# Scalar-engine schedule between batch tiles: where the next tile's early feature slots are copied, relative to the late lookups and batch evacuations

A Trainium2 kernel in raw Bass, reviewed for correctness before it was run.

## The reference

~~~python
import numpy as np
import jax
import jax.numpy as jnp
def _softmax(x, axis=-1):
    return jax.nn.softmax(x, axis=axis)
def _gelu(x):
    return jax.nn.gelu(x, approximate=True)
def _silu(x):
    return jax.nn.silu(x)
def _sigmoid(x):
    return jax.nn.sigmoid(x)
def _layernorm(x, axis=-1, eps=1e-05):
    m = jnp.mean(x, axis=axis, keepdims=True)
    v = jnp.var(x, axis=axis, keepdims=True)
    return (x - m) / jnp.sqrt(v + eps)
def _scatter_add(tgt, idx, src, axis=0):
    return tgt.at[idx].add(src)
def _segment_sum(src, seg, n):
    return jax.ops.segment_sum(src, seg, n)
kernel_name = 'mk_dlrm_tower_d1_rec_r8_af06ba'
def setup_inputs(seed: int=0):
    np.random.seed(seed)
    _w = jnp.asarray
    def _rec_inputs():
        import jax
        import jax.numpy as jnp
        _tk = jax.random.key(seed)
        ids = jnp.stack([jax.random.randint(jax.random.fold_in(_tk, 200 + f), (512,), 0, v, jnp.int32) for f, v in enumerate([12500, 12500, 1000, 1000, 12500, 1000, 1000, 125000, 1250, 1000, 1000, 1250, 1000, 1000, 1250, 1000, 12500, 12500, 1000, 1000, 12500, 12500, 1250, 12500, 1250, 1000])], axis=1)
        tbl_0 = 0.05 * jax.random.normal(jax.random.fold_in(_tk, 500 + 0), (12500, 128), jnp.float32)
        tbl_1 = 0.05 * jax.random.normal(jax.random.fold_in(_tk, 500 + 1), (12500, 128), jnp.float32)
        tbl_2 = 0.05 * jax.random.normal(jax.random.fold_in(_tk, 500 + 2), (1000, 128), jnp.float32)
        tbl_3 = 0.05 * jax.random.normal(jax.random.fold_in(_tk, 500 + 3), (1000, 128), jnp.float32)
        tbl_4 = 0.05 * jax.random.normal(jax.random.fold_in(_tk, 500 + 4), (12500, 128), jnp.float32)
        tbl_5 = 0.05 * jax.random.normal(jax.random.fold_in(_tk, 500 + 5), (1000, 128), jnp.float32)
        tbl_6 = 0.05 * jax.random.normal(jax.random.fold_in(_tk, 500 + 6), (1000, 128), jnp.float32)
        tbl_7 = 0.05 * jax.random.normal(jax.random.fold_in(_tk, 500 + 7), (125000, 128), jnp.float32)
        tbl_8 = 0.05 * jax.random.normal(jax.random.fold_in(_tk, 500 + 8), (1250, 128), jnp.float32)
        tbl_9 = 0.05 * jax.random.normal(jax.random.fold_in(_tk, 500 + 9), (1000, 128), jnp.float32)
        tbl_10 = 0.05 * jax.random.normal(jax.random.fold_in(_tk, 500 + 10), (1000, 128), jnp.float32)
        tbl_11 = 0.05 * jax.random.normal(jax.random.fold_in(_tk, 500 + 11), (1250, 128), jnp.float32)
        tbl_12 = 0.05 * jax.random.normal(jax.random.fold_in(_tk, 500 + 12), (1000, 128), jnp.float32)
        tbl_13 = 0.05 * jax.random.normal(jax.random.fold_in(_tk, 500 + 13), (1000, 128), jnp.float32)
        tbl_14 = 0.05 * jax.random.normal(jax.random.fold_in(_tk, 500 + 14), (1250, 128), jnp.float32)
        tbl_15 = 0.05 * jax.random.normal(jax.random.fold_in(_tk, 500 + 15), (1000, 128), jnp.float32)
        tbl_16 = 0.05 * jax.random.normal(jax.random.fold_in(_tk, 500 + 16), (12500, 128), jnp.float32)
        tbl_17 = 0.05 * jax.random.normal(jax.random.fold_in(_tk, 500 + 17), (12500, 128), jnp.float32)
        tbl_18 = 0.05 * jax.random.normal(jax.random.fold_in(_tk, 500 + 18), (1000, 128), jnp.float32)
        tbl_19 = 0.05 * jax.random.normal(jax.random.fold_in(_tk, 500 + 19), (1000, 128), jnp.float32)
        tbl_20 = 0.05 * jax.random.normal(jax.random.fold_in(_tk, 500 + 20), (12500, 128), jnp.float32)
        tbl_21 = 0.05 * jax.random.normal(jax.random.fold_in(_tk, 500 + 21), (12500, 128), jnp.float32)
        tbl_22 = 0.05 * jax.random.normal(jax.random.fold_in(_tk, 500 + 22), (1250, 128), jnp.float32)
        tbl_23 = 0.05 * jax.random.normal(jax.random.fold_in(_tk, 500 + 23), (12500, 128), jnp.float32)
        tbl_24 = 0.05 * jax.random.normal(jax.random.fold_in(_tk, 500 + 24), (1250, 128), jnp.float32)
        tbl_25 = 0.05 * jax.random.normal(jax.random.fold_in(_tk, 500 + 25), (1000, 128), jnp.float32)
        _rk = jax.random.fold_in(_tk, 7)
        r_dense_features = -0.000520686 + 1.00062 * jax.random.normal(jax.random.fold_in(_rk, 101), (512, 128), jnp.float32)
        W_top1 = 0.0405887 * jax.random.normal(jax.random.fold_in(_tk, 801), (607, 512), jnp.float32)
        W_top2 = 0.0441942 * jax.random.normal(jax.random.fold_in(_tk, 802), (512, 256), jnp.float32)
        W_top3 = 0.0625 * jax.random.normal(jax.random.fold_in(_tk, 803), (256, 1), jnp.float32)
        b_top1 = jnp.zeros((512,), jnp.float32)
        b_top2 = jnp.zeros((256,), jnp.float32)
        return (r_dense_features, ids, tbl_0, tbl_1, tbl_2, tbl_3, tbl_4, tbl_5, tbl_6, tbl_7, tbl_8, tbl_9, tbl_10, tbl_11, tbl_12, tbl_13, tbl_14, tbl_15, tbl_16, tbl_17, tbl_18, tbl_19, tbl_20, tbl_21, tbl_22, tbl_23, tbl_24, tbl_25, W_top1, b_top1, W_top2, b_top2, W_top3)
    r_dense_features, ids, tbl_0, tbl_1, tbl_2, tbl_3, tbl_4, tbl_5, tbl_6, tbl_7, tbl_8, tbl_9, tbl_10, tbl_11, tbl_12, tbl_13, tbl_14, tbl_15, tbl_16, tbl_17, tbl_18, tbl_19, tbl_20, tbl_21, tbl_22, tbl_23, tbl_24, tbl_25, W_top1, b_top1, W_top2, b_top2, W_top3 = _rec_inputs()
    def _L0_rec_setup():
        import jax, jax.numpy as jnp
        import numpy as np
        B, F, D = (2048, 26, 128)
        key = jax.random.key(seed)
        k1, k2 = jax.random.split(key)
        dense_features = jax.random.normal(k1, (B, D), dtype=jnp.float32)
        sparse_values = jax.random.normal(k2, (B, F, D), dtype=jnp.float32)
        return {'dense_features': dense_features, 'sparse_values': sparse_values}
    _L0_rec_all = _L0_rec_setup()
    _L0_rec_in = {k: v for k, v in _L0_rec_all.items() if k in ()}
    del _L0_rec_all
    return {'r_dense_features': r_dense_features, 'ids': ids, 'tbl_0': tbl_0, 'tbl_1': tbl_1, 'tbl_2': tbl_2, 'tbl_3': tbl_3, 'tbl_4': tbl_4, 'tbl_5': tbl_5, 'tbl_6': tbl_6, 'tbl_7': tbl_7, 'tbl_8': tbl_8, 'tbl_9': tbl_9, 'tbl_10': tbl_10, 'tbl_11': tbl_11, 'tbl_12': tbl_12, 'tbl_13': tbl_13, 'tbl_14': tbl_14, 'tbl_15': tbl_15, 'tbl_16': tbl_16, 'tbl_17': tbl_17, 'tbl_18': tbl_18, 'tbl_19': tbl_19, 'tbl_20': tbl_20, 'tbl_21': tbl_21, 'tbl_22': tbl_22, 'tbl_23': tbl_23, 'tbl_24': tbl_24, 'tbl_25': tbl_25, 'W_top1': W_top1, 'b_top1': b_top1, 'W_top2': W_top2, 'b_top2': b_top2, 'W_top3': W_top3}
def reference(r_dense_features, ids, tbl_0, tbl_1, tbl_2, tbl_3, tbl_4, tbl_5, tbl_6, tbl_7, tbl_8, tbl_9, tbl_10, tbl_11, tbl_12, tbl_13, tbl_14, tbl_15, tbl_16, tbl_17, tbl_18, tbl_19, tbl_20, tbl_21, tbl_22, tbl_23, tbl_24, tbl_25, W_top1, b_top1, W_top2, b_top2, W_top3):
    import jax
    import jax.numpy as jnp
    def _L0_rec_ref(dense_features, sparse_values):
        import jax, jax.numpy as jnp
        import numpy as np
        B, F, D = (2048, 26, 128)
        sd = jnp.einsum('bfd,bd->bf', sparse_values, dense_features)
        ss = jnp.einsum('bfd,bgd->bfg', sparse_values, sparse_values)
        iu, ju = jnp.triu_indices(F, k=1)
        pairs = ss[:, iu, ju]
        return jnp.concatenate([dense_features, sd, pairs], axis=1)
    e = jnp.stack([tbl_0[ids[:, 0]], tbl_1[ids[:, 1]], tbl_2[ids[:, 2]], tbl_3[ids[:, 3]], tbl_4[ids[:, 4]], tbl_5[ids[:, 5]], tbl_6[ids[:, 6]], tbl_7[ids[:, 7]], tbl_8[ids[:, 8]], tbl_9[ids[:, 9]], tbl_10[ids[:, 10]], tbl_11[ids[:, 11]], tbl_12[ids[:, 12]], tbl_13[ids[:, 13]], tbl_14[ids[:, 14]], tbl_15[ids[:, 15]], tbl_16[ids[:, 16]], tbl_17[ids[:, 17]], tbl_18[ids[:, 18]], tbl_19[ids[:, 19]], tbl_20[ids[:, 20]], tbl_21[ids[:, 21]], tbl_22[ids[:, 22]], tbl_23[ids[:, 23]], tbl_24[ids[:, 24]], tbl_25[ids[:, 25]]], axis=1)
    z = _L0_rec_ref(r_dense_features, e)
    z = z.reshape(z.shape[0], -1)
    h = jnp.concatenate([z, r_dense_features], axis=1)
    h = jnp.maximum(h @ W_top1 + b_top1, 0.0)
    h = jnp.maximum(h @ W_top2 + b_top2, 0.0)
    y = h @ W_top3
    return y
_drawn_inputs = setup_inputs
def setup_inputs(seed=0):
    import zlib
    import numpy as np
    out = dict(_drawn_inputs(seed))
    spreads = {'b_top1': (0.0, 0.1), 'b_top2': (0.0, 0.1)}
    factors = {}
    for name, (base, spread) in spreads.items():
        noise = np.random.default_rng([zlib.crc32(name.encode()), seed]).standard_normal(out[name].shape)
        drawn = base * np.exp(spread * noise) if base else spread * noise
        out[name] = jnp.asarray(drawn.astype(out[name].dtype))
    for name, factor in factors.items():
        out[name] = (out[name] * factor).astype(out[name].dtype)
    return out
~~~

## The kernel before

This version passed the check below.

~~~python
from contextlib import ExitStack
import concourse.bass as bass
from concourse import mybir
F32 = mybir.dt.float32
F32R = mybir.dt.float32r
I32 = mybir.dt.int32
ALU = mybir.AluOpType
ACT = mybir.ActivationFunctionType
P = 128
SLOTS = 27
PAD = 32
SPG = P // PAD
GROUPS = P // SPG
BATCH = 4
BANK = 512
GPB = 4
UNIT = 2 * GPB
SPAN = SLOTS // 2 + 1
PAIRS = SLOTS * (SLOTS - 1) // 2
PAIR_TILES = [(a, min(a + P, PAIRS)) for a in range(0, PAIRS, P)]
EARLY = 5
LATE = 3
LATE_FROM = 2
LATE_AT = ((0, 1), (0, 3), (1, 1))
LOOKUPS = EARLY + LATE
RING = 3
HOTS = 3
LOADED = 5
AHEAD = ((1, 1, 1, 1, 2), (1, 1, 1, 1, 1), (1, 1, 1, 1, 1))
WARM = 26
SPLIT_BEFORE = EARLY + 2
BEHIND = 1
GAP_CHUNKS = (4, 4)
def look_rows(vocabulary):
    return max(n for n in range(1, P + 1) if vocabulary % n == 0)
def pair_rows(dense_dim, order):
    def row(a, b):
        return dense_dim + a * (SLOTS - 1) - a * (a - 1) // 2 + b - a - 1
    feature = [0] + [f + 1 for f in order]
    rows = []
    for k in range(1, SPAN + 1):
        for c in range(SLOTS - 1):
            rows.append(row(*sorted(feature[s] for s in divmod(c * SLOTS + c + k, SLOTS))))
    return rows[:PAIRS]
def looked_slots(t):
    return EARLY if t < LATE_FROM else LOOKUPS
def dlrm_tower(nc, dense, ids, look_ids, tables, w_dense_a, w_pairs, w_dense_b, w2, columns, out):
    B, D = dense.shape
    L, T = LOOKUPS, len(tables)
    F = T - EARLY
    TILES = B // P
    N1, N2 = w2.shape
    C1, C2 = N1 // P, N2 // P
    LP = look_rows(tables[0].shape[0])
    LC = tables[0].shape[0] // LP
    BATCHES = [[range(a, min(a + BATCH, T)) for a in range(looked_slots(t), T, BATCH)] for t in range(TILES)]
    UNITS = GROUPS // UNIT
    assert D == P and T == SLOTS - 1
    def batches_before(t, j=0):
        return sum(len(b) for b in BATCHES[:t]) + j
    with ExitStack() as ctx:
        def sb(name, shape, dt=F32):
            return ctx.enter_context(nc.sbuf_tensor(name, shape, dt))
        def psum(name, shape):
            return ctx.enter_context(nc.psum_tensor(name, shape, F32))
        def sem(name):
            return ctx.enter_context(nc.semaphore(name))
        ids_sb = sb("ids_sb", [P, TILES, T], I32)
        look_ids_sb = sb("look_ids_sb", [P, L, B], I32)
        look_sb = sb("look_sb", [LP, LOADED, LC, D])
        row_of = sb("row_of", [LP, LC])
        look_hi = sb("look_hi", [LP, RING, LC, D], F32R)
        look_lo = sb("look_lo", [LP, RING, LC, D], F32R)
        minus_row = sb("minus_row", [LP, LC])
        distance = sb("distance", [LP, B])
        one_hot = sb("one_hot", [LP, HOTS, LC, B], F32R)
        dense_sb = sb("dense_sb", [P, TILES, D])
        early = sb("early", [P, 1 + L, B])
        rows = sb("rows", [P, 2, F, D])
        feats = sb("feats", [P, GROUPS, SPG, PAD])
        gram_sb = sb("gram_sb", [P, SLOTS, GROUPS])
        dots_pad = sb("dots_pad", [P, SLOTS + 1, PAD])
        dots = sb("dots", [P, (SLOTS + 1) * SLOTS])
        pairs = sb("pairs", [P, SPAN * (SLOTS - 1)])
        pairs_t = sb("pairs_t", [P, len(PAIR_TILES), P])
        h1 = sb("h1", [P, C1, P])
        h2 = sb("h2", [P, C2, P])
        y = sb("y", [1, B])
        ident = sb("ident", [P, P])
        wd_sb = sb("wd_sb", [P, 2, N1])
        wd_sum = sb("wd_sum", [P, N1])
        wp_sb = sb("wp_sb", [P, len(PAIR_TILES), N1])
        w2_sb = sb("w2_sb", [P, C1, N2])
        columns_sb = sb("columns_sb", [P, C1 + 2 * C2])
        b1_sb, b2_sb, w3_sb = (columns_sb[:, a:b] for a, b in ((0, C1), (C1, C1 + C2), (C1 + C2, C1 + 2 * C2)))
        turn_ps = psum("turn_ps", [P, 2, BATCH, P])
        gram_ps = psum("gram_ps", [P, 2 * UNIT // GPB, BANK])
        pair_ps = psum("pair_ps", [P, BANK])
        look_ps = psum("look_ps", [P, BANK])
        def h1_ps(c):
            return gram_ps[:, c, 0:P]
        def h2_ps(m):
            return (pair_ps if m == 0 else look_ps)[:, 0:P]
        assert C1 == 2 * UNIT // GPB and C2 == 2
        y_ps = pair_ps[0:1, P:2 * P]
        ids_loaded = sem("ids_loaded")
        look_ids_loaded = [sem(f"look_ids_loaded_{i}") for i in range(L)]
        dense_loaded = sem("dense_loaded")
        look_loaded = [sem(f"look_loaded_{i}") for i in range(L)]
        columns_loaded = sem("columns_loaded")
        dense_weights_loaded = sem("dense_weights_loaded")
        wd_summed = sem("wd_summed")
        weights_loaded = sem("weights_loaded")
        gathered = [sem(f"gathered_{f}") for f in range(F)]
        zeroed = sem("zeroed")
        ident_made = sem("ident_made")
        rows_numbered = sem("rows_numbered")
        rows_negated = sem("rows_negated")
        pads_zeroed = sem("pads_zeroed")
        dense_turned = sem("dense_turned")
        dense_kept = sem("dense_kept")
        early_placed = sem("early_placed")
        hot_made = sem("hot_made")
        distance_made = sem("distance_made")
        last_hot_made = sem("last_hot_made")
        hi_made = sem("hi_made")
        lo_made = sem("lo_made")
        looked = sem("looked")
        look_kept = sem("look_kept")
        turned = sem("turned")
        kept = sem("kept")
        gram_done = sem("gram_done")
        drawn_dve = sem("drawn_dve")
        drawn_act = sem("drawn_act")
        dots_turned = sem("dots_turned")
        dots_packed = sem("dots_packed")
        pairs_packed = sem("pairs_packed")
        pairs_turned = sem("pairs_turned")
        pairs_kept = sem("pairs_kept")
        l1_done = sem("l1_done")
        h1_kept = sem("h1_kept")
        l2_done = sem("l2_done")
        h2_kept = [sem(f"h2_kept_{m}") for m in range(C2)]
        l3_done = sem("l3_done")
        y_kept = sem("y_kept")
        y_stored = sem("y_stored")
        def turn_bank(t, j):
            return batches_before(t, j) % 2
        def keep_batch(copy, t, j):
            first, n = 1 + BATCHES[t][j][0], len(BATCHES[t][j])
            src = turn_ps[:, turn_bank(t, j), 0:n, :].rearrange("p f (s q) -> p s q f", s=SPG)
            return copy(feats[:, :, :, first:first + n].rearrange("p q s f -> p s q f"), src)
        def look_samples(i):
            return slice(0 if i < EARLY else LATE_FROM * P, B)
        def look_bank(i):
            samples = look_samples(i)
            bank = pair_ps if i < EARLY and i % 2 else look_ps
            return bank[:, 0:samples.stop - samples.start]
        def between(t, step):
            if t == TILES - 1:
                return [], []
            begin, n = sum(AHEAD[t][:step]), len(BATCHES[t + 1])
            end = begin + AHEAD[t][step] if step < len(AHEAD[t]) else n
            return [EARLY + e for e, at in enumerate(LATE_AT) if at == (t, step)], range(min(begin, n), min(end, n))
        def draw_block(copy, u, s):
            at = slice(s * PAD, (s + 1) * PAD)
            bank = (u % 2) * (UNIT // GPB)
            src = gram_ps[at, bank:bank + UNIT // GPB, 0:GPB * SPG * SLOTS].rearrange(
                "p h (l s c) -> p h l s c", l=GPB, s=SPG)[:, :, :, s, :]
            dst = gram_sb[at, :, u * UNIT:(u + 1) * UNIT].rearrange("p c (h l) -> p h l c", l=GPB)
            return copy(dst, src)
        def first_turned_after(i):
            n = len(BATCHES[0])
            skip = max(EARLY - n, BEHIND)
            return range(max(i - skip, 0), n if i == EARLY - 1 else max(i + 1 - skip, 0))
        block = ctx.enter_context(nc.Block())
        @block.sync
        def _(sp):
            sp.dma_start(ids_sb[:], ids.rearrange("(t p) f -> p t f", p=P)).then_inc(ids_loaded, 16)
            for i in range(L):
                sp.dma_start(look_ids_sb[:, i, :], look_ids[i].partition_broadcast(P)).then_inc(look_ids_loaded[i], 16)
                if i == SPLIT_BEFORE:
                    sp.wait_ge(gathered[F - 1], 16)
                if i >= LOADED:
                    sp.wait_ge(lo_made, i - LOADED + 1)
                sp.dma_start(look_sb[:, i % LOADED, :, :].rearrange("p k d -> p (k d)"),
                             tables[i].rearrange("(p k) d -> p (k d)", k=LC)).then_inc(look_loaded[i], 16)
                if i == 0:
                    sp.dma_start(dense_sb[:], dense.rearrange("(t p) d -> p t d", p=P)).then_inc(dense_loaded, 16)
                if i == EARLY - 1:
                    sp.dma_start(wd_sb[:, 0, :], w_dense_a).then_inc(dense_weights_loaded, 16)
                    sp.dma_start(wd_sb[:, 1, :], w_dense_b).then_inc(dense_weights_loaded, 16)
                    sp.dma_start(columns_sb[:], columns).then_inc(columns_loaded, 16)
            for i, (a, b) in enumerate(PAIR_TILES):
                sp.dma_start(wp_sb[0:b - a, i, :], w_pairs[a:b, :]).then_inc(weights_loaded, 16)
            sp.dma_start(w2_sb[:], w2.rearrange("(c p) n -> p c n", p=P)).then_inc(weights_loaded, 16)
            sp.wait_ge(y_kept, TILES)
            sp.dma_start(out.rearrange("b o -> o b"), y[:]).then_inc(y_stored, 16)
            sp.wait_ge(y_stored, 16)
        WEIGHTS = 16 * (1 + len(PAIR_TILES))
        @block.gpsimd
        def _(pool):
            nc.gpsimd.memset(ident[:], 0.0).then_inc(zeroed, 1)
            nc.gpsimd.iota(row_of[:], [[1, LC]], base=0, channel_multiplier=LC,
                           allow_small_or_imprecise_dtypes=True).then_inc(rows_numbered, 1)
            pool.wait_ge(zeroed, 1)
            nc.gpsimd.affine_select(out=ident[:], in_=ident[:], compare_op=ALU.not_equal, fill=1.0, base=0,
                                    pattern=[[-1, P]], channel_multiplier=1).then_inc(ident_made, 1)
            pool.wait_ge(ids_loaded, 16)
            for t in range(TILES):
                for j, which in enumerate(BATCHES[t]):
                    for f in which:
                        if t >= 1:
                            pool.wait_ge(gathered[f - EARLY], t * 16)
                        if t >= 2:
                            pool.wait_ge(turned, batches_before(t - 2, (f - looked_slots(t - 2)) // BATCH) + 1)
                        nc.gpsimd.indirect_dma_start(
                            out=rows[:, t % 2, f - EARLY, :], out_offset=None, in_=tables[f],
                            in_offset=bass.IndirectOffsetOnAxis(ap=ids_sb[:, t, f:f + 1], axis=0)
                        ).then_inc(gathered[f - EARLY], 16)
        @block.tensor
        def _(pe):
            def look_up(i):
                pe.wait_ge(hot_made, i + 1)
                if i < EARLY:
                    pe.wait_ge(last_hot_made, i + 1)
                pe.wait_ge(lo_made, i + 1)
                if i >= EARLY:
                    pe.wait_ge(look_kept, i)
                elif i >= 2:
                    pe.wait_ge(look_kept, i - 1)
                for k in range(LC):
                    for part in (look_hi, look_lo):
                        last = nc.tensor.matmul(look_bank(i), part[:, i % RING, k, :],
                                                one_hot[:, i % HOTS, k, look_samples(i)],
                                                start=(k == 0 and part is look_hi),
                                                stop=(k == LC - 1 and part is look_lo))
                last.then_inc(looked, 1)
            def turn(t, j):
                if batches_before(t, j) >= 2:
                    pe.wait_ge(kept, batches_before(t, j) - 1)
                for at, f in enumerate(BATCHES[t][j]):
                    pe.wait_ge(gathered[f - EARLY], (t + 1) * 16)
                    last = nc.tensor.transpose(turn_ps[:, turn_bank(t, j), at, :], rows[:, t % 2, f - EARLY, :],
                                               ident[:])
                last.then_inc(turned, 1)
            def gram(t):
                pe.wait_ge(kept, batches_before(t + 1))
                pe.wait_ge(early_placed, t + 1)
                for u in range(UNITS):
                    if u >= 2:
                        pe.wait_ge(drawn_dve, t * UNITS + u - 1)
                        pe.wait_ge(drawn_act, t * UNITS + u - 1)
                    for i in range(UNIT):
                        q = u * UNIT + i
                        at = i % GPB * SPG * SLOTS
                        dst = gram_ps[:, (u % 2) * (UNIT // GPB) + i // GPB, at:at + SPG * SLOTS]
                        last = nc.tensor.matmul(dst.rearrange("p (s c) -> p s c", s=SPG),
                                                feats[:, q, :, :].rearrange("p s c -> p (s c)"),
                                                feats[:, q, :, 0:SLOTS], start=True, stop=True)
                    last.then_inc(gram_done, 1)
            def layer1_dense(t, half):
                for c in range(half * C1 // 2, (half + 1) * C1 // 2):
                    drawn = t * UNITS + UNITS - 1 + c // (UNIT // GPB)
                    pe.wait_ge(drawn_dve, drawn)
                    pe.wait_ge(drawn_act, drawn)
                    nc.tensor.matmul(h1_ps(c), wd_sum[:, c * P:(c + 1) * P], early[:, 0, bass.ds(t * P, P)],
                                     start=True, stop=False)
            def turn_pairs(t):
                pe.wait_ge(pairs_packed, t + 1)
                for i, (a, b) in enumerate(PAIR_TILES):
                    last = nc.tensor.transpose(pair_ps[0:b - a, i * P:(i + 1) * P], pairs[:, a:b], ident[:])
                last.then_inc(pairs_turned, 1)
            def layer1_pairs(t):
                if t == 0:
                    pe.wait_ge(weights_loaded, WEIGHTS)
                for c in range(C1):
                    for i, (a, b) in enumerate(PAIR_TILES):
                        pe.wait_ge(pairs_kept, t * 2 + (1 if b - a == P else 2))
                        last = nc.tensor.matmul(h1_ps(c), wp_sb[0:b - a, i, c * P:(c + 1) * P],
                                                pairs_t[0:b - a, i, :], start=False,
                                                stop=(i == len(PAIR_TILES) - 1))
                    last.then_inc(l1_done, 1)
            def layer2(t):
                pe.wait_ge(look_kept, EARLY + sum(at <= (t, 3) for at in LATE_AT))
                for m in range(C2):
                    for c in range(C1):
                        if m == 0:
                            pe.wait_ge(h1_kept, t * C1 + c + 1)
                        last = nc.tensor.matmul(h2_ps(m), w2_sb[:, c, m * P:(m + 1) * P], h1[:, c, :],
                                                start=(c == 0), stop=(c == C1 - 1))
                    last.then_inc(l2_done, 1)
            def layer3(t):
                for m in range(C2):
                    pe.wait_ge(h2_kept[m], t + 1)
                    last = nc.tensor.matmul(y_ps, w3_sb[:, m:m + 1], h2[:, m, :], start=(m == 0), stop=(m == C2 - 1))
                last.then_inc(l3_done, 1)
            def ahead(t, step):
                late, batches = between(t, step)
                for i in late:
                    look_up(i)
                for j in batches:
                    turn(t + 1, j)
            pe.wait_ge(ident_made, 1)
            for _ in range(WARM):
                nc.tensor.transpose(pair_ps[:, 0:P], ident[:], ident[:])
            pe.wait_ge(dense_loaded, 16)
            for t in range(TILES):
                last = nc.tensor.transpose(turn_ps[:, 1, t, :], dense_sb[:, t, :], ident[:])
            last.then_inc(dense_turned, 1)
            for i in range(EARLY):
                look_up(i)
                if i == 0:
                    pe.wait_ge(dense_kept, 1)
                for j in first_turned_after(i):
                    turn(0, j)
            for t in range(TILES):
                gram(t)
                if t == 0:
                    pe.wait_ge(wd_summed, 1)
                layer1_dense(t, 0)
                ahead(t, 0)
                layer1_dense(t, 1)
                for step, do in enumerate((turn_pairs, layer1_pairs, layer2, layer3)):
                    ahead(t, 1 + step)
                    do(t)
                ahead(t, 5)
        @block.vector
        def _(dve):
            def make_hot(i, chunks=range(LC)):
                samples = look_samples(i)
                if chunks[0] == 0:
                    dve.wait_ge(look_ids_loaded[i], 16)
                    if i >= HOTS:
                        dve.wait_ge(looked, i - HOTS + 1)
                for k in chunks:
                    last = nc.vector.tensor_scalar(one_hot[:, i % HOTS, k, samples], look_ids_sb[0:LP, i, samples],
                                                   row_of[:, k:k + 1], None, ALU.is_equal)
                if chunks[-1] == (LC - 2 if i < EARLY else LC - 1):
                    last.then_inc(hot_made, 1)
            def make_lo(i):
                dve.wait_ge(hi_made, i + 1)
                nc.vector.tensor_tensor(look_lo[:, i % RING, :, :], look_sb[:, i % LOADED, :, :],
                                        look_hi[:, i % RING, :, :].bitcast(F32), ALU.subtract).then_inc(lo_made, 1)
            def tile(t):
                late = [i for i in range(SPLIT_BEFORE, L) if i == SPLIT_BEFORE + t]
                for u in range(UNITS):
                    dve.wait_ge(gram_done, t * UNITS + u + 1)
                    draw_block(nc.vector.tensor_copy, u, 0)
                    draw_block(nc.vector.tensor_copy, u, 1).then_inc(drawn_dve, 1)
                    for i in late:
                        if u < len(GAP_CHUNKS):
                            begin = sum(GAP_CHUNKS[:u])
                            make_hot(i, range(begin, begin + GAP_CHUNKS[u]))
                        elif u == len(GAP_CHUNKS):
                            make_lo(i)
                dve.wait_ge(drawn_dve, (t + 1) * UNITS)
                dve.wait_ge(drawn_act, (t + 1) * UNITS)
                nc.vector.transpose(dots_pad[:, 0:SLOTS, :].rearrange("p c f -> p (c f)"),
                                    gram_sb[:].rearrange("p c q -> p (c q)")).then_inc(dots_turned, 1)
                dve.wait_ge(dots_turned, t + 1)
                nc.vector.tensor_copy(dots[:].rearrange("p (c f) -> p c f", f=SLOTS),
                                      dots_pad[:, :, 0:SLOTS]).then_inc(dots_packed, 1)
                dve.wait_ge(dots_packed, t + 1)
                nc.vector.tensor_copy(pairs[:].rearrange("p (k c) -> p k c", k=SPAN),
                                      dots[:, 1:1 + (SLOTS - 1) * (SLOTS + 1)].rearrange(
                                          "p (c k) -> p k c", k=SLOTS + 1)[:, 0:SPAN, :]).then_inc(pairs_packed, 1)
                dve.wait_ge(pairs_turned, t + 1)
                whole = PAIRS // P
                nc.vector.tensor_copy(pairs_t[:, 0:whole, :],
                                      pair_ps[:, 0:whole * P].rearrange("p (i b) -> p i b", b=P)
                                      ).then_inc(pairs_kept, 1)
                rest = PAIRS - whole * P
                nc.vector.tensor_copy(pairs_t[0:rest, whole, :], pair_ps[0:rest, whole * P:(whole + 1) * P]
                                      ).then_inc(pairs_kept, 1)
                for c in range(C1):
                    dve.wait_ge(l1_done, t * C1 + c + 1)
                    nc.vector.tensor_scalar(h1[:, c, :], h1_ps(c), b1_sb[:, c:c + 1], 0.0,
                                            ALU.add, ALU.max).then_inc(h1_kept, 1)
                dve.wait_ge(l2_done, t * C2 + 1)
                nc.vector.tensor_scalar(h2[:, 0, :], h2_ps(0), b2_sb[:, 0:1], 0.0, ALU.add, ALU.max).then_inc(h2_kept[0], 1)
                dve.wait_ge(l3_done, t + 1)
                nc.vector.tensor_copy(y[:, bass.ds(t * P, P)], y_ps).then_inc(y_kept, 1)
            nc.vector.memset(feats[:, :, :, SLOTS:PAD], 0.0).then_inc(pads_zeroed, 1)
            nc.vector.memset(dots_pad[:, SLOTS, :], 0.0).then_inc(pads_zeroed, 1)
            dve.wait_ge(pads_zeroed, 2)
            dve.wait_ge(rows_numbered, 1)
            for i in range(SPLIT_BEFORE):
                make_hot(i, range(LC - 1 if i < EARLY else LC))
                make_lo(i)
            dve.wait_ge(dense_weights_loaded, 32)
            nc.vector.tensor_tensor(wd_sum[:], wd_sb[:, 0, :], wd_sb[:, 1, :], ALU.add).then_inc(wd_summed, 1)
            dve.wait_ge(columns_loaded, 16)
            for t in range(TILES):
                tile(t)
        @block.scalar
        def _(act):
            def make_hi(i):
                act.wait_ge(look_loaded[i], 16)
                if i >= RING:
                    act.wait_ge(looked, i - RING + 1)
                nc.scalar.copy(look_hi[:, i % RING, :, :], look_sb[:, i % LOADED, :, :]).then_inc(hi_made, 1)
            def make_last_hot(i):
                act.wait_ge(look_ids_loaded[i], 16)
                if i >= HOTS:
                    act.wait_ge(looked, i - HOTS + 1)
                if i >= 1:
                    act.wait_ge(last_hot_made, i)
                nc.scalar.activation(distance[:], look_ids_sb[0:LP, i, :], ACT.Abs,
                                     bias=minus_row[:, LC - 1:LC]).then_inc(distance_made, 1)
                act.wait_ge(distance_made, i + 1)
                nc.scalar.activation(one_hot[:, i % HOTS, LC - 1, :], distance[:], ACT.Relu,
                                     bias=1.0, scale=-1.0).then_inc(last_hot_made, 1)
            def keep_look(i):
                act.wait_ge(looked, i + 1)
                nc.scalar.copy(early[:, 1 + i, look_samples(i)], look_bank(i)).then_inc(look_kept, 1)
            def place_early(t):
                n = 1 + looked_slots(t)
                act.wait_ge(look_kept, looked_slots(t))
                nc.scalar.copy(feats[:, :, :, 0:n].rearrange("p q s f -> p s q f"),
                               early[:, 0:n, t * P:(t + 1) * P].rearrange("p f (s q) -> p s q f", s=SPG)
                               ).then_inc(early_placed, 1)
            def keep(t, j):
                act.wait_ge(turned, batches_before(t, j) + 1)
                keep_batch(nc.scalar.copy, t, j).then_inc(kept, 1)
            act.wait_ge(rows_numbered, 1)
            nc.scalar.activation(minus_row[:], row_of[:], ACT.Copy, scale=-1.0).then_inc(rows_negated, 1)
            act.wait_ge(rows_negated, 1)
            make_hi(0)
            make_last_hot(0)
            act.wait_ge(dense_turned, 1)
            nc.scalar.copy(early[:, 0, :].rearrange("p (t b) -> p t b", b=P), turn_ps[:, 1, :, :]).then_inc(dense_kept, 1)
            make_hi(1)
            make_last_hot(1)
            for i in range(EARLY):
                if i + 2 <= EARLY:
                    make_hi(i + 2)
                if i + 2 < EARLY:
                    make_last_hot(i + 2)
                keep_look(i)
                if i == EARLY - 1:
                    act.wait_ge(dense_kept, 1)
                    place_early(0)
                for j in first_turned_after(i):
                    keep(0, j)
            for i in range(EARLY + 1, SPLIT_BEFORE):
                make_hi(i)
            act.wait_ge(columns_loaded, 16)
            for t in range(TILES):
                for u in range(UNITS):
                    act.wait_ge(gram_done, t * UNITS + u + 1)
                    draw_block(nc.scalar.copy, u, 2)
                    draw_block(nc.scalar.copy, u, 3).then_inc(drawn_act, 1)
                    if u == 0 and SPLIT_BEFORE + t < L:
                        make_hi(SPLIT_BEFORE + t)
                for step in range(6):
                    if step == 4:
                        act.wait_ge(l2_done, (t + 1) * C2)
                        nc.scalar.activation(h2[:, 1, :], h2_ps(1), ACT.Relu, bias=b2_sb[:, 1:2]).then_inc(h2_kept[1], 1)
                    late, batches = between(t, step)
                    for i in late:
                        keep_look(i)
                    for j in batches:
                        keep(t + 1, j)
                    if step == 1 and t + 1 < TILES:
                        place_early(t + 1)
TABLES = SLOTS - 1
def kernel(**inputs):
    import numpy as np
    import concourse.bacc as bacc
    from concourse.bass_utils import run_bass_kernel_spmd
    w1 = np.asarray(inputs["W_top1"])
    dense = np.asarray(inputs["r_dense_features"])
    ids = np.asarray(inputs["ids"])
    B, D = dense.shape
    sizes = [inputs[f"tbl_{i}"].shape[0] for i in range(TABLES)]
    looked = [i for i in range(TABLES) if sizes[i] == min(sizes)][:LOOKUPS]
    order = looked + [i for i in range(TABLES) if i not in looked]
    arrays = {"dense": dense, "ids": ids[:, order], "look_ids": ids[:, looked].T}
    for i in range(TABLES):
        arrays[f"tbl_{i}"] = np.asarray(inputs[f"tbl_{i}"])
    arrays["w_dense_a"] = w1[:D]
    arrays["w_pairs"] = w1[pair_rows(D, order)]
    arrays["w_dense_b"] = w1[-D:]
    arrays["w2"] = np.asarray(inputs["W_top2"])
    arrays["columns"] = np.concatenate([np.asarray(inputs[name]).reshape(-1, P).T
                                        for name in ("b_top1", "b_top2", "W_top3")], axis=1)
    arrays = {name: np.ascontiguousarray(a) for name, a in arrays.items()}
    nc = bacc.Bacc("TRN2", target_bir_lowering=False, num_devices=1)
    aps = {name: nc.dram_tensor(name, a.shape, mybir.dt.from_np(a.dtype), kind="ExternalInput").ap()
           for name, a in arrays.items()}
    out = nc.dram_tensor("out", (B, 1), F32, kind="ExternalOutput").ap()
    dlrm_tower(nc, aps["dense"], aps["ids"], aps["look_ids"], [aps[f"tbl_{i}"] for i in order],
               aps["w_dense_a"], aps["w_pairs"], aps["w_dense_b"], aps["w2"], aps["columns"], out)
    result = run_bass_kernel_spmd(nc, [arrays], core_ids=[0])
    return result.results[0]["out"]
~~~

## The change

After each tile's Gram draw, the scalar engine copies the dense slot and the looked-up slots of the next tile from `early` into `feats` with `place_early(t + 1)`. The change derives the step of that copy from `LATE_AT`, so it always follows the last late lookup kept during the current tile and never comes before step 1. A long copy then no longer stands in front of a lookup evacuation that the tensor engine waits for before layer 2. The arithmetic and every semaphore stay as they were.

~~~diff
--- before.py
+++ after.py
@@ -461,9 +461,9 @@
                     for i in late:
                         keep_look(i)
                     for j in batches:
                         keep(t + 1, j)
-                    if step == 1 and t + 1 < TILES:
+                    if step == max([1] + [at[1] for at in LATE_AT if at[0] == t]) and t + 1 < TILES:
                         place_early(t + 1)
 TABLES = SLOTS - 1
 def kernel(**inputs):
     import numpy as np
~~~

## The check

The check is the build for the chip, then a run in the instruction-level simulator with its race detector on. The run must end, and the outputs must be finite and agree with the reference within bounds. The ways it can end:

A. it passes
B. a data race: two accesses to the same memory (SBUF, PSUM or DRAM) that nothing orders, a PSUM bank conflict among them
C. a semaphore race: a wait that different increments can meet, or an increment or clear that is not ordered with a wait and can change what the wait sees
D. deadlock or hang: instructions wait on each other for ever, whether the build finds the cycle, the simulator stops, or the run times out
E. NaN or inf turns up in an output or on the way
F. wrong values: finite, but they differ from the reference by more than the check allows
G. a read of memory that was never written or still holds another tile's data, or an access out of bounds
H. the build refuses the kernel: no space, an operand or instruction that the hardware rules do not allow, or a check of the builder such as low-precision accumulation
I. the chip stops the program with an error

## The review, before the run

**What moves.** `TILES` is 512 / 128 = 4 and `LATE_AT` is ((0,1), (0,3), (1,1)). The new expression gives max([1, 1, 3]) = 3 for t = 0, max([1, 1]) = 1 for t = 1, and 1 for t = 2. At t = 3 the test `t + 1 < TILES` still stops it. Only `place_early(1)` moves, from step 1 to step 3. It is still issued exactly once per tile, because 3 lies inside `range(6)`, so `early_placed` still reaches 4.

**Deadlock, the first risk.** The scalar engine now needs steps 2 and 3 of tile 0 before it raises `early_placed` to 2.
- The only consumer is `pe.wait_ge(early_placed, t + 1)` in `gram(1)`, which PE reaches after all of tile 0.
- Step 2 needs `turn(1, 2)`. Step 3 needs `look_up(6)` and `turn(1, 3)`. PE issues all three inside tile 0, before `layer2(0)`.
- `look_up(6)` wants `hot_made` and `lo_made` at 7. The vector engine makes both in its prologue, `range(SPLIT_BEFORE)` with `SPLIT_BEFORE` = 7. It also wants `look_kept` at 6, which `keep_look(5)` gives at step 1.
- `layer2(0)` waits for `look_kept` ≥ 5 + 2 = 7. `keep_look(6)` precedes the moved copy, so this wait is met no later than before.
- The scalar wait on `l2_done` at step 4 follows the copy, and the copy depends on nothing from layer 2. No cycle appears.

**`feats`, the place that deserves the least trust.** `gram(0)` reads it, and `place_early(1)` overwrites slots 0:6.
- The scalar engine has already passed `act.wait_ge(gram_done, t * UNITS + u + 1)` for u = 0..3, so `gram(0)` has finished reading.
- The copy now follows `keep(1, 2)` and `keep(1, 3)`. Those write slots 14:18 and 18:22, and all tile 1 batches start at slot 6, so none meets 0:6.
- Both orders of an early copy against batch copies already occurred in the earlier version: `keep(1, 0)` and `keep(1, 1)` came before it, the rest after.
- `gram(1)` waits for all batch copies, `kept` ≥ 11 (5 batches… `BATCHES[0]` has 6, so the count is 6 + 6 = 12), and for `early_placed` ≥ 2. Both writers are covered.

**`early`.** `place_early(1)` reads slots 0:6, samples 128:256. `keep_look(5)` and `keep_look(6)` write slots 6 and 7, samples 256:512, which is disjoint. The slots it reads were ordered by `act.wait_ge(dense_kept, 1)` and `look_kept` ≥ 5. The moved call repeats the second wait.

**`place_early(2)`.** It copies 9 slots at t = 1, step 1, after `keep_look(7)`, and waits for `look_kept` ≥ 8 = 5 + 3. This is unchanged. Its overwrite of slots 6:9, which `keep(1, 0)` wrote, follows `gram(1)` through `gram_done`.

**Semaphores.** `look_kept`, `early_placed` and `kept` are each raised only by the scalar engine, in program order. The wait for `look_kept` ≥ 5 after seven issued increments still rests on the first five. No wait value moved, and no increment was lost.

**PSUM.** The moved instruction touches no PSUM. The reads of `look_ps` by `keep_look(6)` and of `turn_ps` by the batch copies keep their `looked` and `turned` waits. PE still reuses those banks only after `look_kept` and `kept`.

**Batches.** `AHEAD[0]` sums to 6 for six tile 1 batches, and the remaining ones at step 4 still run after the copy. PE and the scalar engine both use `between`, so their orders match.

**Build, layout, numerics.** `place_early` keeps its shapes, dtypes and access patterns. The list expression is plain build-time Python over a global tuple. The values are the same copies in another order, so there is no new rounding and no unwritten read.

Chances: A 96%, B 1.2%, C 0.4%, D 1%, E 0.1%, F 0.6%, G 0.4%, H 0.2%, I 0.1%.

Forecast: A

## The result

The version passed the check.

## An earlier try

An earlier version of this change deadlocked:

~~~text
DeadlockException: Deadlock detected!
simulate(): machine quiescent with 27 timeline(s) still parked — deadlock:
  core 0 I-1350: parked on SemWait { wait: SyncWait { sync_type: semaphore, id: 172, ant_name: Some("l2_done"), wait_mode: sem_ge_imm, wait_value: Some(3), wait_reg: None }, receive_overhead_ns: 7 }
  core 0 I-1352: parked on DeviceAcquire { device: Engine { engine: DVE, component: WAIT_STAGE }, role: OTHER, parts: DeviceParts { mask: 65535, mode: 0 } }
  core 0 I-1354: parked on DeviceAcquire { device: Engine { engine: DVE, component: WAIT_STAGE }, role: OTHER, parts: DeviceParts { mask: 65535, mode: 0 } }
  core 0 I-1355: parked on DeviceAcquire { device: Engine { engine: DVE, component: WAIT_STAGE }, role: OTHER, parts: DeviceParts { mask: 65535, mode: 0 } }
  core 0 I-1357: parked on DeviceAcquire { device: Engine { engine: DVE, component: WAIT_STAGE }, role: OTHER, parts: DeviceParts { mask: 65535, mode: 0 } }
  core 0 I-1358: parked on DeviceAcquire { device: Engine { engine: DVE, component: WAIT_STAGE }, role: OTHER, parts: DeviceParts { mask: 65535, mode: 0 } }
[cut]
~~~

From that version to this one:

~~~diff
--- before.py
+++ after.py
@@ -19,9 +19,9 @@
 PAIRS = SLOTS * (SLOTS - 1) // 2
 PAIR_TILES = [(a, min(a + P, PAIRS)) for a in range(0, PAIRS, P)]
 EARLY = 5
-LATE = 4
+LATE = 3
 LATE_FROM = 2
-LATE_AT = ((0, 1), (0, 3), (1, 1), (1, 3))
+LATE_AT = ((0, 1), (0, 3), (1, 1))
 LOOKUPS = EARLY + LATE
 RING = 3
 HOTS = 3
@@ -462,7 +462,7 @@
                         keep_look(i)
                     for j in batches:
                         keep(t + 1, j)
-                    if step == 1 and t + 1 < TILES:
+                    if step == max([1] + [at[1] for at in LATE_AT if at[0] == t]) and t + 1 < TILES:
                         place_early(t + 1)
 TABLES = SLOTS - 1
 def kernel(**inputs):
~~~

## Why

The earlier try decides most of this. It had `LATE = 4`, a fourth entry (1, 3) in `LATE_AT`, and the copy at `step == 1` for every tile. It deadlocked. The kernel before this change has `LATE = 3` with the same `step == 1` and passed, and the present version passed too.

**How the earlier try stopped, in code order.** With `LATE = 4`, `LOOKUPS` is 9, so `looked_slots(2)` is 9.
- At t = 1, step 1, the scalar engine runs `keep_look(7)`, the eighth increment of `look_kept`. It then enters `place_early(2)`, whose line `act.wait_ge(look_kept, looked_slots(t))` wants 9.
- The ninth increment is in `keep_look(8)`, which stands at step 3 of the same tile, later in the same engine's program. The waiter stands in front of its own holder.
- On PE, `look_up(8)` at `ahead(1, 3)` wants `look_kept` ≥ 8, which is met, and `hot_made` and `lo_made` ≥ 9, which the vector engine raises during the Gram draw of `tile(1)`. `layer2(1)` comes next and wants 5 + 4 = 9. It issues no matmul, so `l2_done` stays at 2 from tile 0.
- In `tile(1)` the vector engine waits for `t * C2 + 1` = 3. That is the first printed line: `l2_done` with `wait_value: Some(3)`. The scalar engine's own waits on `l2_done` are 2, 4, 6 and 8, so the value 3 belongs to the vector engine.

The vector engine's wait is therefore the end of the chain. The scalar engine's parked wait is not among the lines printed, because the log is cut. The chain is read from the code and fits the printed value.

**Why the present version does not stop.** For t = 1 the expression gives 1. `place_early(2)` wants `looked_slots(2)` = 8, and `keep_look(7)` at (1, 1) gives the eighth increment just before it in program order. For t = 0 the expression gives 3. `place_early(1)` wants only 5, which the prologue already supplied, so this move was not needed to end a wait. It is harmless: the sole consumer, `pe.wait_ge(early_placed, t + 1)` in `gram(1)`, comes after all of tile 0 on PE. Everything the scalar engine needs to reach step 3 (`turn(1, 2)`, `look_up(6)`, `turn(1, 3)`) is issued by PE before `layer2(0)`.

**`feats`.** The moved copy overwrites slots 0:6, which `gram(0)` reads. The scalar engine has already passed `act.wait_ge(gram_done, t * UNITS + u + 1)` for all four units. The batch copies that now precede it write slots from 6 upward. `gram(1)` waits for both `kept` ≥ 12 and `early_placed` ≥ 2.

**`early`.** The copy reads slots 0:6 at samples 128:256. The late lookups kept in tile 0 write slots 6 and 7 at samples 256:512.

**Slips that would break it (not run).** A late lookup listed for tile 2 would leave `place_early(2)` waiting at tile 1, because the expression looks only at entries with `at[0] == t`. An entry for tile 0 or 1 with a step above 5 would lie outside `range(6)`, so that tile's copy would never be issued and the next `gram` would wait for ever.

**Not settled.** `LATE = 4` together with the derived step was not run. By the counts above `place_early(2)` would then follow `keep_look(8)`, which removes this cycle; nothing shown tests the rest of that configuration. No timing is shown for any of the versions.

## On a chip

The pass does not show whether the moved copy saves or costs time on a chip, and nothing shown measures that. For stale reads, the Trainium skill's page "VectorE: DVE Perf Modes" reports, from Vector-engine runs and one ScalarE case, that program order alone does not make a same-engine read after write safe; by the code, the moved copy still has its own `look_kept` wait on the lookup slots it reads, and the dense slot is covered by the earlier `act.wait_ge(dense_kept, 1)`.

## The review in hindsight

The forecast was right. The deciding step was the deadlock trace: it put `keep_look(6)` ahead of the moved copy, found `gram(1)` as the only consumer of `early_placed`, and checked that `layer2(0)` needs 7. The line that matches the earlier failure is the one on `place_early(2)`: "after `keep_look(7)`, and waits for `look_kept` ≥ 8 = 5 + 3". That is the count that came to 9 against 8 in the earlier try.

There are two small flaws. The `kept` count is corrected in mid-sentence, from 11 to 12; the final figure is right. The review also calls `place_early(2)` unchanged and goes no further, so it does not say that the new expression ties the copy to the last late lookup of its own tile only. A late lookup in tile 2 would not be covered.

## What to carry to other kernels

When a copy waits for a count that its own engine raises, list that engine's increments in program order and check that enough of them stand before the wait. Repeat the count whenever a schedule table gains an entry: in the earlier try, a ninth lookup kept at step 3 left a wait for 9 at step 1 that could never be met. The parked wait that a tool prints first may be the end of the chain, so follow its value back to the engine that stopped raising it, and go on from what that engine waits for.
